# A change to a kernel

A Trainium2 kernel in raw Bass. Each change is traced through the code before it is run; then its result is given, and at the end why.

## The inputs

From the reference program:

~~~python
kernel_name = 'mk_cond_resid_d4_seqx_r4_f61d52'
~~~

The reference program's inputs, by name, type and shape:

~~~text
x: float32 [8, 256, 512]
cond_2048: float32 [8, 512]
L0_cond_Wq: float32 [256, 256]
L0_cond_Wk: float32 [256, 256]
L0_cond_Wv: float32 [256, 256]
L0_cond_b: float32 [1]
L1_cond_W_emb: float32 [512, 1024]
L1_cond_b_emb: float32 [1024]
L1_cond_g_norm: float32 [512]
L1_cond_W_qkv: float32 [512, 1536]
L1_cond_g_q: float32 [32]
L1_cond_g_k: float32 [32]
L1_cond_W_out: float32 [512, 512]
L2_cond_W_ih: float32 [512, 1536]
L2_cond_W_hh: float32 [512, 1536]
L2_cond_b_ih: float32 [1536]
L2_cond_b_hh: float32 [1536]
L3_cond_rms_weight: float32 [512]
L3_cond_Wk: float32 [512, 512]
L3_cond_Wo: float32 [512, 512]
L3_cond_ln_gamma: float32 [512]
L3_cond_ln_beta: float32 [512]
~~~

## The kernel

This version passes the check below. Parts that the changes do not touch are left out, as marked.

~~~python
from contextlib import ExitStack
import numpy as np
import concourse.bass as bass
from concourse import mybir
F32 = mybir.dt.float32
F16 = mybir.dt.float16
ALU = mybir.AluOpType
ACT = mybir.ActivationFunctionType
AX = mybir.AxisListType
P = 128
B, N, D = 8, 256, 512
H = 16
DH0 = N // H
DH1 = D // H
NC, DC = N // P, D // P
G = H // 4
MC = 3 * DC
NB = 8
TB = N // NB
EPS = 1e-6
QS = 32.0
LOGIT0 = 1.0 / (QS * QS * DH0 ** 0.5)
LOGIT1 = 1.0 / (QS * QS * DH1 ** 0.5)
ROW = 4096.0
MASKED = 60000.0
HS = 2.0 ** 11
WS = 2.0 ** 10
GS = HS * WS
IS = 2.0 ** 6
def build(nc, x, cond, Wq0, Wk0, Wv0, b0, W_emb, b_emb, g_norm, W_qkv, g_q, g_k, W_out,
          W_ih, W_hh, b_ih, b_hh, rms_w, Wk3, Wo3, gamma, beta, out):
    top = ExitStack()
    with top:
        def sem(name):
            return top.enter_context(nc.semaphore(name))
        def sb(ctx, name, shape, dt=F32):
            return ctx.enter_context(nc.sbuf_tensor(name, shape, dt))
        def scratch(name, shape, dt):
            return nc.dram_tensor(name, shape, dt, kind="Internal").ap()
# ... lines 40 to 42 left out
        pA, pB, pC, pD = [top.enter_context(nc.psum_tensor(f"bank_pair_{n}", [P, 2, 512], F32)) for n in "ABCD"]
        xT = sb(top, "xT", [P, DC, B, N])
# ... lines 45 to 60 left out
def as_f32(rep):
    return rep[:, :, :, :].rearrange("p n h d -> p (n h d)").bitcast(F32)
def key_weights(rep):
    start = DC * 3 * D
    return as_f32(rep)[:, start:start + DC * D].rearrange("p (c n) -> p c n", c=DC)
def attention(nc, sem, sb, x, cond, Wq0, Wk0, Wv0, b0, W_emb, b_emb, g_norm, W_qkv, g_q, g_k, W_out,
              mask_rows, parts0, parts1, pA, pB, pC, pD, xT, ident, condT, rep, W_ih, w_ih):
    w_in, w_ih_ld, w_ih_hi, w_ih_lo = w_ih
    with ExitStack() as ctx:
        def t(name, shape, dt=F32):
            return sb(ctx, name, shape, dt)
# ... lines 72 to 114 left out
        tick = t("tick", [P, 1])
# ... lines 116 to 130 left out
        with ExitStack() as prep:
# ... lines 132 to 136 left out
            def _(sp):
                for n, w in enumerate((Wq0, Wk0, Wv0)):
                    sp.dma_start(w0[n], w.rearrange("(c p) n -> p c n", p=P)).then_inc(c_w0, 16)
                sp.dma_start(cond_sb, cond).then_inc(c_cond, 16)
                sp.dma_start(xs[:, :, :], x[bass.ds(0, 1), :, :].rearrange("o (c p) d -> p (o c) d", p=P)).then_inc(ld_x, 16)
                we = W_emb.rearrange("(c p) n -> p c n", p=P)
                for n in range(2):
                    sp.dma_start(wemb[n], we[:, 2 * n:2 * n + 2, :]).then_inc(c_emb, 16)
                sp.wait_ge(c_rows, 2)
                sp.dma_start(mask_rows, rows[:, :, :]).then_inc(c_rows_out, 16)
            @block.scalar
            def _(act):
                nc.scalar.preload_act_table_set("natural_log_exp_and_others")
            @block.gpsimd
            def _(pool):
                pool.wait_ge(c_zero, 2)
                pool.affine_select(out=ident[:, :], in_=ident[:, :], compare_op=ALU.not_equal, fill=1.0,
                                   base=0, pattern=[[-1, P]], channel_multiplier=1).then_inc(c_diag, 1)
                pool.affine_select(out=low_sel[:, :], in_=low_sel[:, :], compare_op=ALU.not_equal, fill=1.0,
                                   base=-66, pattern=[[0, 1]], channel_multiplier=1).then_inc(c_diag, 1)
                for row in (65, 66):
                    pool.dma_start(bcol[row:row + 1, :], b0.rearrange("(a n) -> a n", a=1)).then_inc(c_bias, 16)
                pool.wait_ge(c_diag, 2)
                nc.gpsimd.memset(k_rep[:, :, :].bitcast(F32), 0.0).then_inc(c_fill, 1)
            @block.vector
            def _(dve):
# ... lines 163 to 177 left out
                for n in range(3):
                    src = (pA, pA, pB)[n][:, n % 2, :].rearrange("p (c o) -> p c o", c=NC)
                    nc.vector.tensor_copy(W0T[:, n, :, :], src).then_inc(c_copied, 1)
                dve.wait_ge(c_condt, 1)
                nc.vector.tensor_copy(condT[:, :, :], pC[:, 0, 0:DC * B].rearrange("p (c b) -> p c b", c=DC)).then_inc(c_copied, 1)
# ... lines 183 to 253 left out
        BESIDE = list(beside())
# ... lines 255 to 259 left out
        def _(sp):
            def load_x(b, first=False):
                if not first:
                    sp.wait_ge(v_ps, b)
                    sp.dma_start(xs[:, :, :], x[bass.ds(b, 1), :, :].rearrange("o (c p) d -> p (o c) d", p=P)).then_inc(ld_x, 16)
                    sp.wait_ge(kf_ok, b)
                sp.dma_start(mask_bc[:, :], cond[bass.ds(b, 1), :].broadcast_to([P, D])).then_inc(ld_mask, 16)
            def load_x1(b, first=False):
                if not first:
                    sp.wait_ge(res_ps, b)
                sp.dma_start(x1[:, :, :], x[bass.ds(b, 1), :, :].rearrange("o (c p) d -> p (o c) d", p=P)).then_inc(ld_x1, 16)
            def spread(b, first=False):
                if not first:
                    sp.wait_ge(st_ps, b * U0)
                sp.dma_start(k_rep[64:67, :, :], mask_rows[bass.ds(b, 1), :, :].rearrange("o r t -> (o r) t").unsqueeze(1)
                             .broadcast_to([3, H, D])).then_inc(ld_rows, 16)
                for i, (rep0, rows) in enumerate(((q_rep, ((0, 0), (0, 32), (1, 16), (1, 48))), (k_rep, ((2, 0), (2, 16), (3, 32), (3, 48))))):
                    for n, ready in ((0, q_hi_ok), (1, q_lo_ok)) if i == 0 else ((2, k_hi_ok), (3, k_lo_ok)):
                        sp.wait_ge(ready, b + 1)
                        sp.dma_start(parts0[n].rearrange("(c h) d t -> (h d) c t", c=2), part[n][:, :, :]).then_inc(st_parts, 16)
                    sp.wait_ge(st_parts, b * 64 + (i + 1) * 32)
                    for n, row in rows:
                        sp.dma_start(rep0[row:row + DH0, :, :], parts0[n].rearrange("h d t -> d h t")).then_inc(ld_rep, 16)
            def place_max(b):
                sp.wait_ge(max_ok, b + 1)
                sp.dma_start(q_rep[96:97, :, :].rearrange("o h (c t) -> o (h c) t", c=DC), max_row[:, :]).then_inc(ld_max, 16)
            def move_y(b):
                for g in range(G):
                    sp.wait_ge(y_ok, b * G + g + 1)
                    for j in range(4):
                        r = (4 * g + j) * DH0
                        sp.dma_start(y[r % P:r % P + DH0, r // P, :], y_pad[g % 2][32 * j:32 * j + DH0, :]).then_inc(ld_y[g % 2], 16)
            def spread1(e):
                Q, K = ((0, 0), (0, 64), (1, 32), (1, 96)), ((2, 0), (2, 32), (3, 64), (3, 96))
# ... lines 294 to 341 left out
            def project_v(half):
                for tc in range(2 * half, 2 * half + 2):
                    for c in range(NC):
                        last = nc.tensor.matmul(pC[:, tc // 2, (tc % 2) * N:(tc % 2) * N + N], xs[:, c, tc * P:tc * P + P],
                                                W0T[:, 2, c, :], start=(tc % 2 == 0 and c == 0), stop=(c == NC - 1),
                                                skip_group_check=True)
                if half == 1:
                    last.then_inc(v_ps, 1)
# ... lines 350 to 363 left out
            def max_to_row(b):
                pe.wait_ge(neg_max, b + 1)
                nc.tensor.matmul(pA[0:H * DC, 0, 0:P], head_max[:, :], ident[:, :], start=True, stop=True).then_inc(max_ps, 1)
# ... lines 367 to 372 left out
                def unit(u):
                    return u // 2 // DC, u // 2 % DC, slice(u % 2 * N, u % 2 * N + N)
                def weigh(u):
                    g, kc, queries = unit(u)
                    pe.wait_ge(exp_ok, b * U0 + (u + 1))
                    if u % (2 * DC) == 0 and g >= 2:
                        pe.wait_ge(y_ok, b * G + (g - 1))
                    for j in range(4):
                        last = nc.tensor.matmul(pC[32 * j:32 * j + 32, g % 2, queries], v_aug[:, kc, 4 * g + j, :],
                                                probs[u // 2 % 2][:, j, queries],
                                                start=(u % (2 * DC) == 0), stop=(kc == DC - 1), skip_group_check=True)
                    last.then_inc(pv_ps, 1)
# ... lines 385 to 426 left out
            def v_tokens(e, n):
                tc, c = n // DC, n % DC
                if n == 0:
                    pe.wait_ge(hln_ok, e * M8 + M8)
                if c == 0 and tc == 1:
                    pe.wait_ge(qn_ok, e * M8 + M8)
                last = nc.tensor.matmul(pD[:, tc, :], xnT[:, c, tc * P:tc * P + P], wqkv[:, c, 2 * D:3 * D],
                                        start=(c == 0), stop=(c == DC - 1))
                if n == NC * DC - 1:
                    last.then_inc(v1_ps, 1)
# ... lines 437 to 452 left out
            def max1_to_row(e):
                pe.wait_ge(neg_max1, e + 1)
                nc.tensor.matmul(pC[0:H * NC, 0, 0:P], head_max1[:, :], ident[:, :], start=True, stop=True).then_inc(max1_ps, 1)
# ... lines 456 to 481 left out
            def residual(e, oc):
                if oc == 0:
                    pe.wait_ge(oT_ok, e * G + G)
                o = pD[:, oc // 2, (oc % 2) * N:(oc % 2) * N + N]
                for tc in range(NC):
                    nc.tensor.matmul(o[:, tc * P:tc * P + P], x1[:, tc, oc * P:oc * P + P], ident[:, :],
                                     start=(oc % 2 == 0 and tc == 0), stop=False, skip_group_check=True)
                for c in range(DC):
                    last = nc.tensor.matmul(o, wout[:, c, oc * P:oc * P + P], oT[:, c, :], start=False, stop=(c == DC - 1),
                                            skip_group_check=True)
                if oc == DC - 1:
                    last.then_inc(res_ps, 1)
# ... lines 494 to 511 left out
            def film_chunk(m):
                for k in range(DC):
                    last = nc.tensor.matmul(pD[:, 0, m * B:m * B + B], wemb[k // 2][:, k % 2, m * P:m * P + P], condT[:, k, :],
                                            start=(m == 0 and k == 0), stop=(k == DC - 1), skip_group_check=True)
                last.then_inc(c_film, 1)
# ... lines 517 to 536 left out
        def _(act):
            def q_parts(b):
                act.wait_ge(q_ps, b + 1)
                nc.scalar.activation(q_hi[:, :, :], pA[:, :, :], ACT.Copy, scale=QS).then_inc(q_hi_ok, 1)
            def kv_parts(b):
                act.wait_ge(kf_ok, b + 1)
                nc.scalar.activation(k_hi[:, :, :], kf[:, :, :], ACT.Copy).then_inc(k_hi_ok, 1)
                act.wait_ge(v_ps, b + 1)
                nc.scalar.activation(v_aug[:, :, :, 0:DH0], pC[:, :, :].rearrange("p a (b h d) -> p (a b) h d", b=2, d=DH0),
                                     ACT.Copy).then_inc(v_ok, 1)
            def max_rows(b):
                act.wait_ge(max_ps, b + 1)
                nc.scalar.activation(max_row[:, :], pA[0:H * DC, 0, 0:P], ACT.Copy).then_inc(max_ok, 1)
            def attend(b):
                for u in range(U0):
                    act.wait_ge(st_ps, b * U0 + (u + 1))
                    if u >= 4:
                        act.wait_ge(pv_ps, b * U0 + (u - 3))
                    nc.scalar.activation(probs[u // 2 % 2][:, :, u % 2 * N:u % 2 * N + N],
                                         pair[u % 2][:, :, :].rearrange("p a (b t) -> p (a b) t", b=2), ACT.Exp, scale=LOGIT0).then_inc(exp_ok, 1)
                act.wait_ge(sums_ok, b * G + G)
                nc.scalar.activation(sums[:, :], sums[:, :], ACT.Ln).then_inc(log0_ok, 1)
                act.wait_ge(log0_ok, b + 1)
                nc.scalar.activation(sums[:, :], sums[:, :], ACT.Exp, scale=-1.0).then_inc(inv_ok, 1)
            def token_rms(e):
                for c in range(NC):
                    if c < NC - 1:
                        act.wait_ge(x1_ok, e * (NC - 1) + (c + 1))
                    else:
                        act.wait_ge(x1_last, e + 1)
                    nc.scalar.activation(xn[:, c, :], x1[:, c, :], ACT.Square, accum_out=sq_sum[:, c:c + 1]).then_inc(ss_ok, 1)
                act.wait_ge(ss_ok, e * 2 + 2)
                nc.scalar.activation(rstd[:, :], sq_sum[:, :], ACT.Ln, bias=eps_d[:, 0:1]).then_inc(sse_ok, 1)
                act.wait_ge(sse_ok, e + 1)
                nc.scalar.activation(rstd[:, :], rstd[:, :], ACT.Exp, scale=-0.5).then_inc(rstd_ok, 1)
            def qk_chunk(e, m):
                def head_rms(m):
                    act.wait_ge(hss_ps, e * M8 + (m + 1))
                    if m >= 2:
                        act.wait_ge(qn_ok, e * M8 + (m - 1))
                    nc.scalar.activation(head_rstd[m % 2][:, :], pD[:, 0, 0:N], ACT.Ln, bias=eps_h[:, 0:1]).then_inc(hln_ok, 1)
                    act.wait_ge(hln_ok, e * M8 + (m + 1))
                    nc.scalar.activation(head_rstd[m % 2][:, :], head_rstd[m % 2][:, :], ACT.Exp, scale=-0.5).then_inc(hrs_ok, 1)
                def hi_part(m):
                    if m == 0 and not isinstance(e, int):
                        act.wait_ge(st_parts, e * 64 + 128)
                    act.wait_ge(qn_ok, e * M8 + (m + 1))
                    nc.scalar.activation(hi1[:, m // DC, m % DC, :], qn[m % 2][:, :], ACT.Copy).then_inc(hi_ok, 1)
                if m < M8:
                    act.wait_ge(qk_ps, e * M8 + (m + 1))
# ... lines 587 to 595 left out
            def inverse1(e, g):
                act.wait_ge(pv1_ps, e * G + (g + 1))
                if g >= 1:
                    act.wait_ge(oT_ok, e * G + g)
                nc.scalar.activation(inv_sum[:, :], pD[:, g % 2, N:2 * N], ACT.Ln).then_inc(log1_ok, 1)
                act.wait_ge(log1_ok, e * G + (g + 1))
                nc.scalar.activation(inv_sum[:, :], inv_sum[:, :], ACT.Exp, scale=-1.0).then_inc(inv1_ok, 1)
            def steps(order, e, b):
                for kind, n in order:
# ... lines 605 to 608 left out
                    elif kind == "v" and n == NC * DC - 1:
                        act.wait_ge(v1_ps, e + 1)
                        nc.scalar.activation(v1[:, :, :], pD[:, :, :], ACT.Copy).then_inc(v1_ok, 1)
                    elif kind == "row1":
                        act.wait_ge(max1_ps, e + 1)
                        nc.scalar.activation(max1_row[:, :], pC[0:H * NC, 0, 0:P], ACT.Copy).then_inc(max1_ok, 1)
                    elif kind == "score1":
                        act.wait_ge(st1_ps, e * H + (n + 1))
# ... lines 617 to 637 left out
            for k in range(DC):
                nc.scalar.activation(w_in[:, 0, k, :], w_ih_f32[:, k, :], ACT.Copy, scale=WS).then_inc(w_ih_hi, 1)
            steps(ALONE1[ROW1:], B - 1, None)
        @block.vector
        def _(dve):
            def q_parts(b, first=False):
                dve.wait_ge(q_hi_ok, b + 1)
                nc.vector.scalar_tensor_tensor(out=q_lo[:, :, :], in0=pA[:, :, :], scalar=QS, in1=q_hi[:, :, :],
                                               op0=ALU.mult, op1=ALU.subtract).then_inc(q_lo_ok, 1)
                if not first:
                    add_last(b - 1)
                dve.wait_ge(ld_mask, b * 16 + 16)
                dve.wait_ge(k_ps, b + 1)
                for c in range(NC):
                    last = nc.vector.scalar_tensor_tensor(out=kf[:, c, :], in0=pB[:, c, :], scalar=QS, in1=mask_bc[:, :],
                                                          op0=ALU.mult, op1=ALU.mult)
                last.then_inc(kf_ok, 1)
            def k_part(b):
                dve.wait_ge(kf_ok, b + 1)
                dve.wait_ge(k_hi_ok, b + 1)
                nc.vector.tensor_tensor(k_lo[:, :, :], kf[:, :, :], k_hi[:, :, :], ALU.subtract).then_inc(k_lo_ok, 1)
            def attend(b):
                for g in range(G):
                    dve.wait_ge(pv_ps, b * U0 + 2 * DC * (g + 1))
                    if g >= 1:
                        dve.wait_ge(y_ok, b * G + g)
                    nc.vector.memset(tick[:, :], 0.0).then_inc(ticked, 1)
                    nc.vector.stream_shuffle(sums[:, :], pC[:, g % 2, :], [16 + n % 16 for n in range(32)]).then_inc(sums_ok, 1)
                    if g < G - 1:
# ... lines 667 to 672 left out
            def add_last(e):
                for n in range(2):
                    dve.wait_ge(ld_y[n], e * 128 + 128)
                dve.wait_ge(ld_x1, e * 16 + 16)
                nc.vector.tensor_tensor(x1[:, NC - 1, :], x1[:, NC - 1, :], y[:, NC - 1, :], ALU.add).then_inc(x1_last, 1)
            def normalise(e):
                dve.wait_ge(rstd_ok, e + 1)
                for c in range(NC):
                    nc.vector.tensor_scalar(xn[:, c, :], x1[:, c, :], rstd[:, c:c + 1], D ** 0.5, ALU.mult, ALU.mult).then_inc(xn_ok, 1)
            def tokens(e):
                dve.wait_ge(xnT_ps, e + 1)
                for c in range(DC):
                    nc.vector.tensor_scalar(xnT[:, c, :], pD[:, c // 2, (c % 2) * N:(c % 2) * N + N],
                                            film_scale[:, c, bass.ds(e, 1)], film_shift[:, c, bass.ds(e, 1)],
                                            ALU.mult, ALU.add).then_inc(xnT_ok, 1)
            def qk_chunk(e, m):
                def lo_part(m):
                    dve.wait_ge(hi_ok, e * M8 + (m + 1))
                    nc.vector.tensor_tensor(lo1[:, m // DC, m % DC, :], qn[m % 2][:, :], hi1[:, m // DC, m % DC, :],
                                            ALU.subtract).then_inc(lo_ok, 1)
                dve.wait_ge(hrs_ok, e * M8 + (m + 1))
                if m >= 2:
# ... lines 695 to 722 left out
            def residual(e):
                dve.wait_ge(res_ps, e + 1)
                dve.wait_ge(oT_ok, e * G + G)
                nc.vector.tensor_tensor(xT[:, :, bass.ds(e, 1), :].rearrange("p c o t -> p c (o t)"),
                                        pD[:, :, :].rearrange("p a (b t) -> p (a b) t", b=2), oT[:, :, :], ALU.add).then_inc(xT_ok, 1)
# ... lines 728 to 731 left out
            dve.wait_ge(c_b, 2)
            nc.vector.tensor_tensor(brow[64:67, :], bcol[64:67, :], brow[64:67, :], ALU.subtract).then_inc(c_b, 1)
            dve.wait_ge(c_b, 3)
            nc.vector.tensor_scalar(q_rep[64:67, :, :], q_rep[64:67, :, :], brow[64:67, 0:1], None, ALU.add).then_inc(c_b, 1)
# ... lines 736 to 763 left out
            for k in range(DC):
                dve.wait_ge(w_ih_hi, k + 1)
                nc.vector.scalar_tensor_tensor(out=w_in[:, 1, k, :], in0=w_ih_f32[:, k, :], scalar=WS, in1=w_in[:, 0, k, :],
                                               op0=ALU.mult, op1=ALU.subtract).then_inc(w_ih_lo, 1)
            steps(ALONE1[ROW1 + 1:], B - 1, None)
            residual(B - 1)
        @block.gpsimd
        def _(pool):
            pair_of_rows = float(np.array([ROW, ROW], np.float16).view(np.float32)[0])
            nc.gpsimd.memset(v_aug[:, :, :, DH0:], 1.0).then_inc(c_later, 1)
            for tile, v in ((bemb_c, b_emb), (gn_c, g_norm)):
                pool.dma_start(tile[:, :], v.rearrange("(c p) -> p c", p=P), allow_slow_non_contiguous=True).then_inc(c_vec, 16)
            pool.wait_ge(c_later, 1)
            nc.gpsimd.memset(k_rep[96:97, :, :].bitcast(F32), pair_of_rows).then_inc(c_later, 1)
            pool.wait_ge(c_later, 2)
            nc.gpsimd.memset(max1_rows[:, :, :].bitcast(F32), 0.0).then_inc(c_later, 1)
            for j in range(4):
                for tile, v in ((gq, g_q), (gk, g_k)):
                    pool.dma_start(tile[32 * j:32 * j + 32, :], v.rearrange("(p a) -> p a", a=1)).then_inc(c_vec, 16)
            with pool.Fori(0, B) as b:
                pool.wait_ge(ld_x1, b * 16 + 16)
                for c in range(NC - 1):
                    for n in range(2):
                        pool.wait_ge(ld_y[n], b * 128 + 64 * (c + 1))
                    nc.gpsimd.tensor_tensor(x1[:, c, :], x1[:, c, :], y[:, c, :], ALU.add).then_inc(x1_ok, 1)
def recurrence(nc, sem, sb, W_ih, W_hh, b_ih, b_hh, Wk3, Wo3, pA, pB, pC, pD, xT, ident, condT, rep, w_ih, woT, block_sums,
               norm, norm_from):
    with ExitStack() as ctx:
        def t(name, shape, dt=F32):
            return sb(ctx, name, shape, dt)
# ... lines 794 to 798 left out
        gi_n = t("gi_n", [P, N + 1 + TB, DC, B])
        X_PART = DC * B * TB
        x_part = gi_n[:, :, :, :].rearrange("p t c b -> p (t c b)")[:, (TB + 1) * DC * B:].bitcast(F16)
        def x_rows(blk, part, first, chunks):
            return x_part[:, bass.ds(blk * (2 * X_PART) + (part * X_PART + first * B * TB), chunks * B * TB)]
        bias_in = t("bias_in", [P, MC])
# ... lines 805 to 819 left out
        tick = t("tick2", [P, 1])
# ... lines 821 to 826 left out
        x_hi, x_lo, later_hi, later_lo, gi_ps, gi_out, begun, seeded, zeros = (
            sem("gru_" + n) for n in ("x_hi", "x_lo", "later_hi", "later_lo", "gi_ps", "gi_out", "begun", "seeded", "zeros"))
# ... lines 829 to 831 left out
        n_in, h_un, x_add, ticked = (sem("gru_" + n) for n in ("n_in", "h_un", "x_add", "ticked"))
        block = ctx.enter_context(nc.Block())
        CHUNKS = (range(0, 1), range(1, DC))
        SLICE = (slice(0, 1), slice(1, DC))
# ... lines 836 to 839 left out
        BLOCKS = N // TB
        BODY = 2
        TURN = 8
        ROWS = MC * TURN // TB
        TERMS = 4 * DC
        SHARE = ROWS * TERMS // TURN
        RZ = 2 * DC
        W_HH_FROM = 3
        def halves(ps):
            return ps.rearrange("p (c s b) -> p c b s", s=2, b=B)
        def blocks(eng, step, product):
            with eng.Fori(0, BLOCKS - 1) as blk:
                with eng.Fori(0, TB // TURN) as q:
                    for j in range(TURN):
                        step(blk * TB + q * TURN + j, j % 2, blk)
                        product(blk + 1, q, j)
            with eng.Fori(0, TB // BODY) as k:
                for j in range(BODY):
                    step(k * BODY + (N - TB + j), j, BLOCKS - 1)
        def row_chunk(q, i):
            return q + RZ if i == ROWS - 1 else q * (ROWS - 1) + i
        def ended(j):
            return [i for i in range(ROWS) if j * SHARE < (i + 1) * TERMS <= (j + 1) * SHARE]
        @block.sync
        def _(sp):
            sp.dma_start(bih_c[:, :], b_ih.rearrange("(c p) -> p c", p=P), allow_slow_non_contiguous=True).then_inc(b_ld, 16)
            sp.dma_start(bhh_c[:, :], b_hh.rearrange("(c p) -> p c", p=P), allow_slow_non_contiguous=True).then_inc(b_ld, 16)
            sp.dma_start(staged, W_hh.rearrange("(c p) n -> p c n", p=P)).then_inc(w_ld, 16)
            for tile, w in ((wk, Wk3), (wo, Wo3)):
                sp.dma_start(tile, w.rearrange("(c p) n -> p c n", p=P)).then_inc(wko_ld, 16)
            *columns, gamma_bc, norm_ld = norm
            cond, rms_w, beta, gamma = norm_from
            for tile, row in zip(columns, (cond[1:2, :].rearrange("a n -> (a n)"), rms_w, beta)):
                sp.dma_start(tile[:, :], row.rearrange("(c p) -> p c", p=P), allow_slow_non_contiguous=True).then_inc(norm_ld, 16)
            sp.dma_start(gamma_bc[:, :], gamma.rearrange("(a n) -> a n", a=1).broadcast_to([P, D])).then_inc(norm_ld, 16)
        @block.tensor
        def _(pe):
            def input_product(blk, m, n, bank):
                k, w, part = n // 4, n // 2 % 2, n % 2
                return nc.tensor.matmul(bank, w_in[w][:, k, bass.ts(m, P)], x_rows(blk, part, k, 1), start=(n == 0), stop=(n == TERMS - 1))
            def step(step, j, blk):
                pe.wait_ge(seeded, step * 6 + 5)
                def gate(ps, first, part, ks):
                    for c in CHUNKS[part]:
                        o = (c - CHUNKS[part][0]) * 2 * B
                        for k in ks:
                            for w in w_part:
                                last = nc.tensor.matmul(ps[part][:, o:o + 2 * B], w[:, k, (first + c) * P:(first + c) * P + P],
                                                        moving[:, k, :, :].rearrange("p s b -> p (s b)"), start=False,
                                                        stop=(k == DC - 1), skip_group_check=True)
                    return last
                pe.wait_ge(lo_done, step * 2 + 1)
                for ps, first in ((pR, 0), (pN, 2 * DC), (pZ, DC)):
                    for part in range(2):
                        if ps is pZ and part == 1:
                            pe.wait_ge(seeded, step * 6 + 6)
                        gate(ps, first, part, CHUNKS[0])
                pe.wait_ge(lo_done, step * 2 + 2)
                for part in range(2):
                    for ps, first, done in ((pR, 0, r_ps), (pN, 2 * DC, n_ps), (pZ, DC, z_ps)):
                        gate(ps, first, part, CHUNKS[1]).then_inc(done, 1)
            def product(blk, q, j):
                if j == 0:
                    pe.wait_ge(later_lo, blk)
                for at in range(j * SHARE, (j + 1) * SHARE):
                    i, n = at // TERMS, at % TERMS
                    if n == 0 and i == 0:
                        pe.wait_ge(gi_out, blk * MC + q * ROWS)
                    if n == 0 and i >= 2:
                        pe.wait_ge(gi_out, blk * MC + q * ROWS + (i - 1))
                    last = input_product(blk, row_chunk(q, i), n, pG[i % 2])
                    if n == TERMS - 1:
                        last.then_inc(gi_ps, 1)
            def first_products(m):
                if m >= 2:
                    pe.wait_ge(gi_out, m - 1)
                for n in range(TERMS):
                    if m == 0 and n % 4 == 0:
                        pe.wait_ge(x_lo, n // 4 + 1)
                    last = input_product(0, m, n, pG[m % 2])
                last.then_inc(gi_ps, 1)
            def transpose(n):
                w, bank = ((wk, pA), (wk, pB), (wo, pC), (wo, pA))[n]
                if n == 3:
                    pe.wait_ge(wT_ok, 1)
                for hf in range(2):
                    kc = 2 * (n % 2) + hf
                    for hc in range(DC):
                        last = nc.tensor.transpose(bank[:, hf, hc * P:hc * P + P], w[:, kc, hc * P:hc * P + P], ident[:, :])
                last.then_inc(wT_ps, 1)
# ... lines 930 to 946 left out
        def _(act):
            for k in range(DC):
                nc.scalar.activation(x_rows(0, 0, k, 1).rearrange("p (b t) -> p b t", b=B), xT[:, k, :, 0:TB], ACT.Copy).then_inc(x_hi, 1)
            nc.scalar.preload_act_table_set("sigmoid_and_others")
            def seed(step, kind, part):
                c0, c1 = SLICE[part].start, SLICE[part].stop
                if kind == "n":
                    ps, src = pN, bias_hn[:, c0:c1, :]
                else:
                    first = DC if kind == "z" else 0
                    ps, src = pZ if kind == "z" else pR, gi_rz[:, bass.ds(step, 1), first + c0:first + c1, :].rearrange("p o c b -> p (o c) b")
                nc.scalar.activation(ps[part].rearrange("p (c s b) -> p c s b", s=2, b=B),
                                     src.unsqueeze(2).broadcast_to([P, c1 - c0, 2, B]), ACT.Copy).then_inc(seeded, 1)
            def step(step, j, blk):
                def gate(kind, part):
                    src, dst, ready, done, func = {
                        "r": (r_pre, r_gate, r_sum, r_ok, ACT.Sigmoid), "z": (z_pre, z_gate, z_sum, z_ok, ACT.Sigmoid),
                        "n": (n_pre, cand, n_sum, n_ok, ACT.Tanh)}[kind]
                    act.wait_ge(ready, step * 2 + (part + 1))
                    nc.scalar.activation(dst[:, SLICE[part], :], src[:, SLICE[part], :], func, scale=1.0 / GS).then_inc(done, 1)
                gate("r", 0)
                gate("z", 0)
                seed(step + 1, "r", 0)
                gate("r", 1)
                gate("n", 0)
                seed(step + 1, "z", 0)
                seed(step + 1, "r", 1)
                seed(step + 1, "n", 0)
                act.wait_ge(n_mul, step * 2 + 2)
                seed(step + 1, "n", 1)
                gate("n", 1)
                gate("z", 1)
                seed(step + 1, "z", 1)
            def evacuate(blk, count, m, bank, is_n):
                act.wait_ge(gi_ps, blk * MC + count)
                src = bank.rearrange("p (b t) -> p b t", b=B)
                if is_n:
                    dst, scale = gi_n[:, bass.ts(blk, TB), bass.ds(m - RZ, 1), :], GS / WS
                else:
                    dst, scale = gi_rz[:, bass.ts(blk, TB), bass.ds(m, 1), :], GS / 2 / WS
                nc.scalar.activation(dst.rearrange("p t o b -> p b (t o)"), src, ACT.Identity, bias=bias_in[:, bass.ds(m, 1)],
                                     scale=scale).then_inc(gi_out, 1)
            def product(blk, q, j):
                for i in ended(j):
                    evacuate(blk, q * ROWS + (i + 1), row_chunk(q, i), pG[i % 2], i == ROWS - 1)
                if j == TURN - 2:
                    act.wait_ge(gi_out, blk * MC + q * ROWS + (ROWS - 1))
            act.wait_ge(b_ok, 4)
            for m in range(MC):
                if W_HH_FROM <= m < W_HH_FROM + DC:
                    k = m - W_HH_FROM
                    if k == 0:
                        act.wait_ge(w_ld, 16)
                    nc.scalar.activation(w_part[0][:, k, :], staged[:, k, :], ACT.Copy, scale=WS).then_inc(w_hi, 1)
                evacuate(0, m + 1, m, pG[m % 2], m >= RZ)
            act.wait_ge(begun, 1)
            act.wait_ge(gi_out, MC)
            act.wait_ge(zeros, 1)
            for kind in "rnz":
                for part in range(2):
                    seed(0, kind, part)
            blocks(act, step, product)
        @block.vector
        def _(dve):
            for k in range(DC):
                dve.wait_ge(x_hi, k + 1)
                nc.vector.tensor_tensor(x_rows(0, 1, k, 1).rearrange("p (b t) -> p b t", b=B), xT[:, k, :, 0:TB], x_rows(0, 0, k, 1).rearrange('p (b t) -> p b t', b=B), ALU.subtract).then_inc(x_lo, 1)
            dve.wait_ge(b_ld, 32)
            nc.vector.tensor_tensor(bias_in[:, 0:RZ], bih_c[:, 0:RZ], bhh_c[:, 0:RZ], ALU.add).then_inc(b_ok, 1)
            nc.vector.tensor_scalar(bias_in[:, RZ:], bih_c[:, RZ:], GS, None, ALU.mult).then_inc(b_ok, 1)
            nc.vector.tensor_scalar(bias_hn[:, :, :], bhh_c[:, RZ:].unsqueeze(2).broadcast_to([P, DC, B]), GS / 2, None, ALU.mult).then_inc(b_ok, 1)
            dve.wait_ge(b_ok, 3)
            nc.vector.tensor_scalar(bias_in[:, 0:RZ], bias_in[:, 0:RZ], GS / 2, None, ALU.mult).then_inc(b_ok, 1)
            nc.vector.tensor_scalar(state[1][:, :, :], condT[:, :, :], HS, None, ALU.mult).then_inc(h_ok, 1)
            for part in range(2):
                nc.vector.tensor_scalar(moving[:, SLICE[part], 0, :], condT[:, SLICE[part], :], HS, None, ALU.mult).then_inc(hi_done, 1)
            dve.wait_ge(h_ok, 1)
            for part in range(2):
                dve.wait_ge(hi_done, part + 1)
                nc.vector.tensor_tensor(moving[:, SLICE[part], 1, :], state[1][:, SLICE[part], :], moving[:, SLICE[part], 0, :],
                                        ALU.subtract).then_inc(lo_done, 1)
            for k in range(DC):
                dve.wait_ge(w_hi, k + 1)
                nc.vector.scalar_tensor_tensor(out=w_part[1][:, k, :], in0=staged[:, k, :], scalar=WS, in1=w_part[0][:, k, :],
                                               op0=ALU.mult, op1=ALU.subtract).then_inc(w_lo, 1)
            for n, (w, bank) in enumerate(((wkT, pA), (wkT, pB), (woT, pC), (woT, pA))):
                dve.wait_ge(wT_ps, n + 1)
                kc = 2 * (n % 2)
                nc.vector.tensor_copy(w[:, :, kc * P:kc * P + 2 * P].rearrange("p h (f k) -> p f h k", f=2),
                                      bank[:, :, :].rearrange("p f (h k) -> p f h k", h=DC)).then_inc(wT_ok, 1)
            def step(step, j, blk):
                old, new = state[1 - j % 2], state[j % 2]
                def sum_r(part):
                    dve.wait_ge(r_ps, step * 2 + (part + 1))
                    nc.vector.tensor_reduce(r_pre[:, SLICE[part], :], halves(pR[part]), AX.X, ALU.add).then_inc(r_sum, 1)
                def sum_z(part):
                    dve.wait_ge(z_ps, step * 2 + (part + 1))
                    nc.vector.tensor_reduce(z_pre[:, SLICE[part], :], halves(pZ[part]), AX.X, ALU.add).then_inc(z_sum, 1)
                def mul_n(part):
                    dve.wait_ge(n_ps, step * 2 + (part + 1))
                    dve.wait_ge(r_ok, step * 2 + (part + 1))
                    nc.vector.tensor_tensor(n_terms[:, SLICE[part], 0:2, :], pN[part].rearrange("p (c s b) -> p c s b", s=2, b=B),
                                            r_gate[:, SLICE[part], :].unsqueeze(2).broadcast_to([P, len(CHUNKS[part]), 2, B]),
                                            ALU.mult).then_inc(n_mul, 1)
                def sum_n(part):
                    if part == 0:
                        dve.wait_ge(n_in, step + 1)
                    dve.wait_ge(n_mul, step * 2 + (part + 1))
                    nc.vector.tensor_reduce(n_pre[:, SLICE[part], :], n_terms[:, SLICE[part], :, :].rearrange("p c s b -> p c b s"), AX.X,
                                            ALU.add).then_inc(n_sum, 1)
                def kept(part):
                    dve.wait_ge(z_ok, step * 2 + (part + 1))
                    nc.vector.tensor_tensor(z_old[:, SLICE[part], :], z_gate[:, SLICE[part], :], old[:, SLICE[part], :], ALU.mult).then_inc(zh_ok, 1)
                def taken(part):
                    if part == 0:
                        dve.wait_ge(n_ok, step * 2 + 1)
                    nc.vector.scalar_tensor_tensor(out=z_new[:, SLICE[part], :], in0=z_gate[:, SLICE[part], :], scalar=1.0,
                                                   in1=cand[:, SLICE[part], :], op0=ALU.subtract, op1=ALU.mult).then_inc(zn_ok, 1)
                def new_state(part):
                    dve.wait_ge(zn_ok, step * 2 + (part + 1))
                    for out, done in ((moving[:, SLICE[part], 0, :], hi_done), (new[:, SLICE[part], :], st_ok)):
                        nc.vector.scalar_tensor_tensor(out=out, in0=z_new[:, SLICE[part], :], scalar=-HS, in1=z_old[:, SLICE[part], :],
                                                       op0=ALU.mult, op1=ALU.add).then_inc(done, 1)
                def lo_part(part):
                    dve.wait_ge(st_ok, step * 2 + (part + 1))
                    nc.vector.tensor_tensor(moving[:, SLICE[part], 1, :], new[:, SLICE[part], :], moving[:, SLICE[part], 0, :],
                                            ALU.subtract).then_inc(lo_done, 1)
                sum_r(0)
                dve.wait_ge(x_add, step + 1)
                sum_z(0)
                mul_n(0)
                sum_r(1)
                sum_n(0)
                kept(0)
                mul_n(1)
                taken(0)
                sum_n(1)
                sum_z(1)
                new_state(0)
                lo_part(0)
                kept(1)
                taken(1)
                new_state(1)
                lo_part(1)
            def nothing(*_):
                pass
            blocks(dve, step, nothing)
        @block.gpsimd
        def _(pool):
            def input_n(step):
                nc.gpsimd.tensor_copy(n_terms[:, :, 2, :], gi_n[:, bass.ds(step, 1), :, :].rearrange("p o c b -> p (o c) b")).then_inc(n_in, 1)
            def step(step, j, blk):
                pool.wait_ge(lo_done, step * 2 + 4)
                input_n(step + 1)
                pool.wait_ge(x_add, step + 2)
                nc.gpsimd.tensor_tensor(unscaled[:, :, :], state[j % 2][:, :, :], unit[:, :, :], ALU.mult).then_inc(h_un, 1)
                pool.wait_ge(h_un, step + 1)
                xt = xT[:, :, :, bass.ds(step, 1)].rearrange("p c b o -> p c (b o)")
                nc.gpsimd.tensor_tensor(xt, xt, unscaled[:, :, :], ALU.add).then_inc(x_add, 1)
                pool.wait_ge(x_add, step + 3)
                pool.wait_ge(summed, step + 1)
                nc.gpsimd.tensor_tensor(tick[:, :], unit[:, 0, 0:1], unit[:, 0, 0:1], ALU.mult).then_inc(ticked, 1)
                total = block_sums[:, :, :, bass.ds(blk, 1)].rearrange("p c b o -> p c (b o)")
                nc.gpsimd.tensor_tensor(total, total, xt, ALU.add).then_inc(summed, 1)
            def product(blk, q, j):
                if j == TURN - 2:
                    pool.wait_ge(gi_out, blk * MC + q * ROWS + ROWS)
            nc.gpsimd.memset(block_sums[:, :, :, :], 0.0).then_inc(summed, 1)
            nc.gpsimd.memset(unit[:, :, :], 1.0 / HS).then_inc(x_add, 1)
            nc.gpsimd.memset(gi_n[:, N:N + 1, :, :], 0.0).then_inc(x_add, 1)
            nc.gpsimd.memset(gi_rz[:, N:, :, :], 0.0).then_inc(zeros, 1)
            with pool.Fori(1, BLOCKS) as blk:
                src = xT[:, :, :, bass.ts(blk, TB)]
                hi, lo = (x_rows(blk, n, 0, DC).rearrange("p (c b t) -> p c b t", c=DC, b=B) for n in range(2))
                nc.gpsimd.tensor_copy(hi, src).then_inc(later_hi, 1)
                pool.wait_ge(later_hi, blk)
                nc.gpsimd.tensor_tensor(lo, src, hi, ALU.subtract).then_inc(later_lo, 1)
            pool.wait_ge(later_lo, BLOCKS - 1)
            pool.wait_ge(gi_out, MC)
            input_n(0)
            blocks(pool, step, product)
def block_attention(nc, sem, sb, out, pA, pB, pC, pD, xT, ident, wkT, woT, block_sums, norm, w_in):
    R = B * NB
    query_c, rms_c, beta_c, gamma_bc, norm_ld = norm
    with ExitStack() as ctx:
        def t(name, shape, dt=F32):
            return sb(ctx, name, shape, dt)
        query = t("query", [P, DC])
        ones = t("ones", [P, P])
        eps_d = t("eps_d3", [P, 1])
        eps_1 = t("eps_1", [P, 1])
        tick = t("tick3", [P, 2 * NC])
        key_sq = t("key_sq", [P, DC, 2, R])
        key_rstd = t("key_rstd", [P, R])
        score = t("score", [P, B, NB])
        smax = t("smax", [P, B])
        sden = t("sden", [P, B])
        block_proj = t("block_proj", [P, DC, R])
        weighted = t("weighted", [P, DC, B, NB])
        projT = t("projT", [P, DC, B])
        xp = t("xp", [P, DC, B, N])
        xb = t("xb", [P, DC, B, N])
        stats = [t(f"stats{n}", [P, NC, 6]) for n in range(2)]
        mv = [t(f"mv{n}", [P, NC, 2]) for n in range(2)]
        ln_rstd = [t(f"ln_rstd{n}", [P, NC]) for n in range(2)]
        ln_shift = [t(f"ln_shift{n}", [P, NC]) for n in range(2)]
        places = w_in[:, :, :, :].rearrange("p s c n -> p (s c n)").bitcast(F32)
        places = [places[:, n * NC * D:(n + 1) * NC * D].rearrange("p (c d) -> p c d", c=NC) for n in range(4)]
        ln, ln_g = places[0:2], places[2:4]
        res = t("res", [P, B, NC, D])
        ones_ok, qw_ok, key_ps, sq_ok, dot_ok, sum_ps, rs_ok, sm, bp_ps, bp_ok, wt_ok, pj_ok, xb_act, xb_dve, xp_dve, xp_act, xp_pool = (
            sem("blk_" + n) for n in ("ones", "qw", "key_ps", "sq", "dot", "sum_ps", "rs", "sm", "bp_ps", "bp", "wt", "pj",
                                      "xb_act", "xb_dve", "xp_dve", "xp_act", "xp_pool"))
        y_ps, xb_ps, st_ok, mv_ok, log_ok, rstd_ok, shift_ok, ln_ok, g_ok, res_ok, stored, ticked = (
            sem("norm_" + n) for n in ("y_ps", "xb_ps", "st", "mv", "log", "rstd", "shift", "ln", "g", "res", "stored", "ticked"))
        block = ctx.enter_context(nc.Block())
        banks = ((pA, pB), (pC, pD))
        XP = ((range(0, 2), xp_dve), (range(2, 5), xp_act), (range(5, B), xp_pool))
        XB_ACT = DC // 2
        LAST = B // 2 - 1
        @block.sync
        def _(sp):
            with sp.Fori(0, B) as b:
                for tc in range(NC):
                    sp.wait_ge(res_ok, b * NC + (tc + 1))
                    sp.dma_start(out[bass.ds(b, 1), tc * P:tc * P + P, :].rearrange("o p d -> p (o d)"),
                                 res[:, bass.ds(b, 1), tc, :].rearrange("p o d -> p (o d)")).then_inc(stored, 16)
            sp.wait_ge(stored, 16 * B * NC)
        @block.tensor
        def _(pe):
# ... lines 1177 to 1183 left out
            def project_sums(kc):
                for c in range(DC):
                    last = nc.tensor.matmul(pC[:, 0, kc * R:kc * R + R], woT[:, c, kc * P:kc * P + P], sumsT[c],
                                            start=(kc == 0 and c == 0), stop=(c == DC - 1), skip_group_check=True)
                return last
# ... lines 1189 to 1198 left out
            last.then_inc(bp_ps, 1)
            def tile_of(src, bank, b, tc):
                for c in range(DC):
                    last = nc.tensor.transpose(bank[:, tc, c * P:c * P + P], src[:, c, b, tc * P:tc * P + P], ident[:, :])
                return last
            def projected(b):
                for elements, done in XP:
                    if b in elements:
                        pe.wait_ge(done, (b + 1 - elements[0]) * DC)
            pe.wait_ge(xb_act, XB_ACT)
            pe.wait_ge(xb_dve, DC - XB_ACT)
            def with_beta(b):
                for tc in range(NC):
                    if b >= 2:
                        pe.wait_ge(res_ok, b * NC + tc - 3)
                    tile_of(xb, banks[b % 2][1], b, tc).then_inc(xb_ps, 1)
# ... lines 1215 to 1218 left out
            def with_projection(b):
                projected(b)
                for tc in range(NC):
                    if b >= 2:
                        pe.wait_ge(ln_ok, b * NC + tc - 3)
                    tile_of(xp, banks[b % 2][0], b, tc).then_inc(y_ps, 1)
# ... lines 1225 to 1230 left out
        def _(act):
# ... lines 1232 to 1236 left out
            for c in range(XB_ACT):
                if c == 1:
# ... lines 1239 to 1242 left out
                    act.wait_ge(bp_ps, 1)
                    nc.scalar.activation(block_proj[:, :, :], pC[:, 0, 0:DC * R].rearrange("p (c r) -> p c r", c=DC), ACT.Copy).then_inc(bp_ok, 1)
                    act.wait_ge(sm, 3)
                    nc.scalar.activation(score[:, :, :], score[:, :, :], ACT.Exp).then_inc(sm, 1)
                nc.scalar.activation(xb[:, c, :, :], xT[:, c, :, :], ACT.Identity, bias=beta_c[:, c:c + 1]).then_inc(xb_act, 1)
            act.wait_ge(pj_ok, 1)
            for b in XP[1][0]:
                for c in range(DC):
                    nc.scalar.activation(xp[:, c, b, :], xT[:, c, b, :], ACT.Identity, bias=projT[:, c, b:b + 1]).then_inc(xp_act, 1)
            with act.Fori(0, B // 2) as i:
                for n in range(2):
# ... lines 1254 to 1262 left out
        def _(dve):
# ... lines 1264 to 1273 left out
            for c in range(XB_ACT, DC):
                if c == DC - 1:
# ... lines 1276 to 1280 left out
                    dve.wait_ge(sm, 2)
                    nc.vector.tensor_tensor(score[:, :, :], score[:, :, :], smax[:, :].unsqueeze(2).broadcast_to([P, B, NB]), ALU.subtract).then_inc(sm, 1)
                nc.vector.tensor_scalar(xb[:, c, :, :], xT[:, c, :, :], beta_c[:, c:c + 1], None, ALU.add).then_inc(xb_dve, 1)
            dve.wait_ge(sm, 4)
            nc.vector.tensor_reduce(sden[:, :], score[:, :, :], AX.X, ALU.add).then_inc(sm, 1)
# ... lines 1286 to 1296 left out
            for b in XP[0][0]:
                for c in range(DC):
                    nc.vector.tensor_scalar(xp[:, c, b, :], xT[:, c, b, :], projT[:, c, b:b + 1], None, ALU.add).then_inc(xp_dve, 1)
            def statistics(i, n):
                for tc in range(NC):
                    dve.wait_ge(y_ps, i * 2 * NC + (n * NC + tc + 1))
                    nc.vector.bn_stats(stats[n][:, tc, :], banks[n][0][:, tc, :]).then_inc(st_ok, 1)
                for tc in range(NC):
                    dve.wait_ge(st_ok, i * 2 * NC + (n * NC + tc + 1))
                    nc.vector.memset(tick[:, n * NC + tc:n * NC + tc + 1], 0.0).then_inc(ticked, 1)
                    nc.vector.bn_aggr(mv[n][:, tc, :], stats[n][:, tc, :]).then_inc(mv_ok, 1)
            def shift(i, n):
                dve.wait_ge(rstd_ok, i * 2 + (n + 1))
                nc.vector.scalar_tensor_tensor(out=ln_shift[n][:, :], in0=mv[n][:, :, 0:1].rearrange("p c o -> p (c o)"), scalar=-1.0,
                                               in1=ln_rstd[n][:, :], op0=ALU.mult, op1=ALU.mult).then_inc(shift_ok, 1)
            def result(i, n):
                for tc in range(NC):
                    if tc == 0:
                        dve.wait_ge(xb_ps, i * 2 * NC + (n * NC + NC))
                    dve.wait_ge(g_ok, i * 2 * NC + (n * NC + tc + 1))
                    nc.vector.tensor_tensor(res[:, bass.ds(i * 2 + n, 1), tc, :].rearrange("p o d -> p (o d)"), banks[n][1][:, tc, :],
                                            ln_g[n][:, tc, :], ALU.add).then_inc(res_ok, 1)
# ... lines 1319 to 1328 left out
        @block.gpsimd
        def _(pool):
            pool.wait_ge(pj_ok, 1)
            for b in XP[2][0]:
                for c in range(DC):
                    nc.gpsimd.tensor_tensor(xp[:, c, b, :], xT[:, c, b, :], projT[:, c, b:b + 1].broadcast_to([P, N]), ALU.add).then_inc(xp_pool, 1)
            with pool.Fori(0, B // 2) as i:
                for n in range(2):
                    for tc in range(NC):
                        pool.wait_ge(ln_ok, i * 2 * NC + (n * NC + tc + 1))
                        nc.gpsimd.tensor_tensor(ln_g[n][:, tc, :], ln[n][:, tc, :], gamma_bc[:, :], ALU.mult).then_inc(g_ok, 1)
_INS = ['x', 'cond_2048', 'L0_cond_Wq', 'L0_cond_Wk', 'L0_cond_Wv', 'L0_cond_b', 'L1_cond_W_emb', 'L1_cond_b_emb', 'L1_cond_g_norm',
        'L1_cond_W_qkv', 'L1_cond_g_q', 'L1_cond_g_k', 'L1_cond_W_out', 'L2_cond_W_ih', 'L2_cond_W_hh', 'L2_cond_b_ih', 'L2_cond_b_hh',
        'L3_cond_rms_weight', 'L3_cond_Wk', 'L3_cond_Wo', 'L3_cond_ln_gamma', 'L3_cond_ln_beta']
def kernel(**inputs):
# ... lines 1344 to 1349 left out
    for name in _INS:
        a = _np.ascontiguousarray(inputs[name])
        arrays[f"in_{name}_dram"] = a
        args.append(nc.dram_tensor(f"in_{name}_dram", a.shape, _mybir.dt.from_np(a.dtype), kind="ExternalInput").ap())
    args.append(nc.dram_tensor("out_0_dram", (B, N, D), F32, kind="ExternalOutput").ap())
# ... lines 1355 to 1358 left out
~~~

## The check

Each version is built for the chip and then run in the instruction-level simulator with its race detector on. The run must end, and the outputs must be finite and agree with the reference within bounds. A version can fail by a data race, a semaphore race, a deadlock, NaN or inf, wrong values, a read of memory that it has not written, or a refusal by the build. The simulator fills memory that was never written with NaN and refuses most reads of bytes that still belong to an earlier tile. The race detector takes semaphore waits and drains, with what follows from them, as order. Queue order serves between TensorE's matmuls and transposes, except in the row-tile case below; on another engine it does not order a compute instruction's write after an earlier compute instruction's read, whatever the distance. It also counts as data races, when nothing orders them, two engines on one PSUM bank and 32-partition quadrant, reads included; two matmuls from different row tiles of one tiling mode into one bank and quadrant; and two Pool instructions in which different Q7 cores both read or both write the same 16 partitions, the cores being counted from each operand's start partition. A wait on an engine's compute instruction covers its earlier compute instructions. Most reads of SBUF or PSUM bytes last written under another tensor's name are refused, padding included.

## Change 1, to the kernel above

~~~diff
--- before.py
+++ after.py
@@ -998,6 +998,9 @@
                     if k == 0:
                         act.wait_ge(w_ld, 16)
                     nc.scalar.activation(w_part[0][:, k, :], staged[:, k, :], ACT.Copy, scale=WS).then_inc(w_hi, 1)
+                if m + 1 < BLOCKS:
+                    nc.scalar.activation(x_rows(m + 1, 0, 0, DC).rearrange("p (c b t) -> p c b t", c=DC, b=B), xT[:, :, :, bass.ts(m + 1, TB)],
+                                         ACT.Copy).then_inc(later_hi, 1)
                 evacuate(0, m + 1, m, pG[m % 2], m >= RZ)
             act.wait_ge(begun, 1)
             act.wait_ge(gi_out, MC)
@@ -1025,15 +1028,24 @@
                 dve.wait_ge(hi_done, part + 1)
                 nc.vector.tensor_tensor(moving[:, SLICE[part], 1, :], state[1][:, SLICE[part], :], moving[:, SLICE[part], 0, :],
                                         ALU.subtract).then_inc(lo_done, 1)
+            def split(blk):
+                dve.wait_ge(later_hi, blk)
+                hi, lo = (x_rows(blk, n, 0, DC).rearrange("p (c b t) -> p c b t", c=DC, b=B) for n in range(2))
+                nc.vector.tensor_tensor(lo, xT[:, :, :, bass.ts(blk, TB)], hi, ALU.subtract).then_inc(later_lo, 1)
+            for blk in range(1, 4):
+                split(blk)
             for k in range(DC):
                 dve.wait_ge(w_hi, k + 1)
                 nc.vector.scalar_tensor_tensor(out=w_part[1][:, k, :], in0=staged[:, k, :], scalar=WS, in1=w_part[0][:, k, :],
                                                op0=ALU.mult, op1=ALU.subtract).then_inc(w_lo, 1)
+            split(4)
             for n, (w, bank) in enumerate(((wkT, pA), (wkT, pB), (woT, pC), (woT, pA))):
                 dve.wait_ge(wT_ps, n + 1)
                 kc = 2 * (n % 2)
                 nc.vector.tensor_copy(w[:, :, kc * P:kc * P + 2 * P].rearrange("p h (f k) -> p f h k", f=2),
                                       bank[:, :, :].rearrange("p f (h k) -> p f h k", h=DC)).then_inc(wT_ok, 1)
+                if n + 5 < BLOCKS:
+                    split(n + 5)
             def step(step, j, blk):
                 old, new = state[1 - j % 2], state[j % 2]
                 def sum_r(part):
@@ -1115,12 +1127,6 @@
             nc.gpsimd.memset(unit[:, :, :], 1.0 / HS).then_inc(x_add, 1)
             nc.gpsimd.memset(gi_n[:, N:N + 1, :, :], 0.0).then_inc(x_add, 1)
             nc.gpsimd.memset(gi_rz[:, N:, :, :], 0.0).then_inc(zeros, 1)
-            with pool.Fori(1, BLOCKS) as blk:
-                src = xT[:, :, :, bass.ts(blk, TB)]
-                hi, lo = (x_rows(blk, n, 0, DC).rearrange("p (c b t) -> p c b t", c=DC, b=B) for n in range(2))
-                nc.gpsimd.tensor_copy(hi, src).then_inc(later_hi, 1)
-                pool.wait_ge(later_hi, blk)
-                nc.gpsimd.tensor_tensor(lo, src, hi, ALU.subtract).then_inc(later_lo, 1)
             pool.wait_ge(later_lo, BLOCKS - 1)
             pool.wait_ge(gi_out, MC)
             input_n(0)
~~~

### Trace

1. The hunks, in order.
   - Scalar prologue, loop `for m in range(MC)`: for m + 1 < BLOCKS, one Copy of `xT[:, :, :, bass.ts(m + 1, TB)]` into `x_rows(m + 1, 0, 0, DC)` (bytes of `gi_n`), +1 on `later_hi`.
   - Vector prologue: a helper `split(blk)` waits `later_hi` and writes the low part, `x_rows(blk, 1, 0, DC)`, +1 on `later_lo`. Blocks 1 to 3 run before the `w_hi` loop.
   - `split(4)` runs after the `w_hi` loop, and `split(n + 5)` after transpose copies n = 0, 1, 2.
   - Pool: the Fori that wrote both parts of blocks 1 to 7 is removed. The four memsets and the waits `later_lo` >= 7 and `gi_out` >= 12 stay.

2. Constants. N = 256, B = 8, DC = 4, BLOCKS = 8, TB = 32, MC = 12, X_PART = 4 * 8 * 32 = 1024 fp16. One `gi_n` row (one t) is 32 fp32, or 64 fp16. `gi_n` has 256 + 1 + 32 = 289 rows, 9248 fp32. `x_part` starts at fp32 33 * 32 = 1056, which is row 33, and holds 8192 fp32 = 16384 fp16 = 8 * 2048. The last block fits exactly.

3. Operand shapes. The Scalar output is [P, 4, 8, 32] fp16 and its input is [P, 4, 8, 32] fp32 from `xT`, both in SBUF. The DVE subtract has the same shapes, with fp16 output and all operands starting at partition 0. The high part has 1024 elements, as the rearrange expects. These operands are legal, and both inputs start in the same quadrant.

4. Counts. m = 0 gives block 1, m = 3 gives block 4, m = 6 gives block 7, and m = 7 gives none: seven increments of `later_hi`, all from Scalar in order. `split` runs for 1, 2, 3, 4, then 5, 6, 7 (n = 3 gives 8, skipped): seven increments of `later_lo`. Pool's `pool.wait_ge(later_lo, BLOCKS - 1)` wants 7. PE's `pe.wait_ge(later_lo, blk)` receives blk + 1, from 1 to 7. One engine makes each semaphore's increments, so a count names one set of finished writes.

5. Can the new waits form a cycle? `split(3)` needs Scalar at m = 2, which has passed `gi_ps` >= 2 (evacuations of m = 0 and 1). PE produces those from `x_lo`, which DVE finished at its start. Scalar's own early wait is `b_ok` >= 4, met by DVE before `split(1)`. The first `w_hi` comes at m = 3 and does not depend on a split. The `w_hi` loop ends only at m = 6, by which time blocks 4 to 6 have been copied and block 7's copy is next in Scalar's queue, with no wait before it. So `split(4)` to `split(7)` add no dependence back on DVE. PE lines 930 to 946, which order the transposes and products, are left out. The `w_hi` waits already stood before the `wT_ps` waits, so the printed order shows no new cycle.

6. Is `xT` still unmodified when it is copied? Its writer in this phase is Pool's `nc.gpsimd.tensor_tensor(xt, xt, unscaled...)`, after `later_lo` >= 7. Each `later_lo` follows a `later_hi` wait, so both the Scalar reads and the DVE reads precede that write. This order is complete.

7. Do block-0 evacuations touch the new writes? They write `gi_n` rows 0 to 31, since `bass.ts(0, TB)`. `x_rows(1)` starts at row 33 + 32 = 65. For later blocks the evacuation of block blk writes rows 32*blk to 32*blk + 31, while x block blk starts at row 33 + 32*blk. Evacuating block 1 overwrites rows 32 to 63, which belong to x block 0, and those reads ended with the first products. There is no overlap with a new write here.

8. What else writes the x area? One Pool line is left: `nc.gpsimd.memset(gi_n[:, N:N + 1, :, :], 0.0).then_inc(x_add, 1)`, row 256. Does row 256 lie in an x block? Block 6 begins at row 33 + 192 = 225. Its high part is 1024 fp16 = 16 rows, 225 to 240. Its low part is rows 241 to 256. In fp32 elements the low part is 1056 + (6 * 2048 + 1024) / 2 = 7712 up to 8224, and the memset is 8192 up to 8224. They share 32 fp32, or 128 bytes per partition: chunk c = 3, b = 6 and 7 of block 6's low part. Block 7 begins at row 257 and is clear.

9. How were these two ordered before? Both were on Pool: the memset came first in its queue and `nc.gpsimd.tensor_tensor(lo, ...)` later, with each core serving its own partitions. The hunk moves the second writer to DVE, while the memset remains on Pool. The pair now needs a semaphore path, since the Trainium skill's big-picture page says engines run in parallel and synchronise only through semaphores.

10. Is there such a path from the memset to `split(6)`? The memset raises `x_add` to 2. Printed waits on `x_add` are in DVE's step (`dve.wait_ge(x_add, step + 1)`) and in Pool's own step. DVE's step comes after all the splits. The next Pool memset raises `zeros`, and a wait on `zeros` would cover the `gi_n` memset too. The printed one is Scalar's `act.wait_ge(zeros, 1)`, after the whole m loop and so after all seven high copies. `summed` is waited on only by Pool in the printed recurrence.

11. DVE's own waits before `split(6)` are `x_hi`, `b_ld`, `b_ok`, `hi_done`, `h_ok`, `later_hi`, `w_hi` and `wT_ps`. Scalar feeds `x_hi`, `later_hi` and `w_hi`, with upstream waits `b_ok`, `w_ld` and `gi_ps`. PE feeds `wT_ps` and `gi_ps`, with printed waits `x_lo`, `gi_out` and `wT_ok`. SP feeds `b_ld` and `w_ld` with no wait printed in this block. None of these reaches Pool. PE's lines 930 to 946 could hold a wait on a Pool semaphore, but no printed line shows one.

12. Could the reverse order exist, DVE before the memset? Pool issues its four memsets at block entry with no wait before them; its first wait, `later_lo`, comes after all four. So neither direction is ordered. If the memset landed late, 64 low-part values per partition would become zero. In practice it probably lands early, so the numbers may be right, but the pair of writes stays unordered.

13. Remaining places. Pool's `input_n` reads of row 256 come after `later_lo` >= 7, which orders them after DVE. Scalar's high copies touch no Pool-written row: block 6 high ends at row 240 and block 7 high starts at row 257. `gi_rz[:, N:]` is another tensor. The Copies on Scalar sit beside Copy and Identity activations and share no bytes with them.

14. Weighing. Counts, shapes, `xT` order and progress all hold. The fault is the write-write overlap at `gi_n` row 256 between Pool's memset and DVE's `split(6)`, with no semaphore path in the printed code. It does not depend on timing for the detector. The forecast is a data race, with the unseen PE lines as the only reservation.

Verdict before the run: it fails with a data race (chance of passing: 6 in 100).

### Result

The version failed with a data race.

~~~text
RaceCondition: Single-core race (core 0)
WRITE(gi_n) without proper synchronization with prior op WRITE(gi_n) which is Pool instruction #42, but this WRITE is only synchronized with Pool instructions through #39.
Prior Instruction I-6204 :  PL Memset out=[dt.float32@gi_n_set+8192:[[9248, 128], [1, 32]]] mode=Const constant=0  update:S[gru_x_add]++1
Current Instruction I-5712 : DVE TensorTensor wait:S[gru_later_hi]>=6 out=[dt.float16@gi_n_set+15424:[[18496, 128], [1, 1024]]] in=[dt.float32@xT_set+192:[[8192, 128], [256, 32], [1, 32]], dt.float16@gi_n_set+14400:[[18496, 128], [1, 1024]]] op=AluOpType.subtract  update:S[gru_later_lo]++1
~~~

## Trying a fix

Step 8 found this overlap: the prior write is Pool's I-6204, `gi_n` fp32 8192 to 8224, and the current write is DVE's I-5712, whose fp16 offset 15424 is fp32 7712. DVE needs a wait covering that memset, whose own increment makes `x_add` 2.

~~~diff
--- before.py
+++ after.py
@@ -1033,4 +1033,5 @@
                 hi, lo = (x_rows(blk, n, 0, DC).rearrange("p (c b t) -> p c b t", c=DC, b=B) for n in range(2))
                 nc.vector.tensor_tensor(lo, xT[:, :, :, bass.ts(blk, TB)], hi, ALU.subtract).then_inc(later_lo, 1)
+            dve.wait_ge(x_add, 2)
             for blk in range(1, 4):
                 split(blk)
~~~

The wait puts the `gi_n` memset before every split, so block 6's low part is written second. Pool issues the two memsets that raise `x_add` before any wait of its own, so no cycle appears. The third increment needs `lo_done` at 4, which DVE raises only after this wait, so the count is safe. A second fault in the left-out PE lines or in the moved copies is the remaining risk, and it looks small. Chance of passing: 90 in 100.

The patched version passed the check.

The pass confirms that `dve.wait_ge(x_add, 2)` orders the memset before `split(6)` without deadlock; the patched version was not run on a chip. This cures the fault. It adds more order than needed, since blocks 1 to 5 and 7 share no byte with the memset. A wait directly before `split(n + 5)` at n = 1 would hold back less. Nothing of the change is given up.

## Why change 1 failed

By the check's statement, two engines' writes to the same bytes need order from semaphore waits or drains. Before the change, `pool.wait_ge(later_hi, blk)` gave it: it waited on a Pool copy issued after the memset, so it covered the memset too. With the copy on Scalar, the same count proves nothing of Pool. On a chip a late memset would zero 64 low values per partition. It is likely early in practice; not run.

The trace in hindsight. The forecast was right, by the true cause. Step 8 decided it with the shared elements, and steps 10 and 11 found no path from Pool to DVE.

Step 7 is false in "rows 32 to 63, which belong to x block 0": that block holds rows 33 to 64, so row 32 is outside it. Its "There is no overlap with a new write here" holds only for the evacuations of blocks 0 and 1: evacuating block 2 writes rows 64 to 95, of which rows 65 to 95 lie in x block 1, but only after a `gi_ps` count that follows PE's reads of that block. The forecast is unaffected. Step 9 explains the old order by queue and cores and omits `pool.wait_ge(later_hi, blk)`, which covered the memset.

Steps 5 and 11 rested partly on left-out PE lines. The message settles the doubt in step 11: no order reached the memset. The patched version's pass shows that those lines close no cycle with the new waits.

To carry over. When work moves to another engine, compute the byte range of each moved read and write, in aliased buffers too. Check it against every access left on the old engine, small memsets included. Where the two share bytes and at least one writes, find a semaphore path between them; a wait on the old engine's own semaphore may have given that order before.
